# A change to a kernel

A Trainium2 kernel in raw Bass. Each change is traced through the code before it is run; then its result is given, and at the end why.

## The kernel

This version passes the check below. Parts that the changes do not touch are left out, as marked.

~~~python
from contextlib import ExitStack
import concourse.bass as bass
from concourse import mybir
F32 = mybir.dt.float32
BF16 = mybir.dt.bfloat16
I32 = mybir.dt.int32
ALU = mybir.AluOpType
ACT = mybir.ActivationFunctionType
AX = mybir.AxisListType
P = 128
SLOTS = 4
BSLOTS = 4
R = 6
# ... lines 14 to 17 left out
class Counter:
    def __init__(self, sem):
        self.sem = sem
        self.base = 0
    def at(self, n):
        return n + self.base
    def close(self, steps):
        self.base += steps
def gnn_kernel(nc, A, out):
    x_in = A["x"]
    N, D = x_in.shape
    E = A["src"].shape[0]
    T = -(-E // P)
    EP = P * T
    FULLP = E // T
    RESTE = E - FULLP * T
    assert D == 256 and T % SLOTS == 0 and N < 256 * 256
    ITERS = T // SLOTS
    AUX = 4
    DW = D + AUX
    HEAD = N + 1
    AGGR = -(-(HEAD + P) // P) * P
    BATCH = P * R
    NBATCH = N // BATCH
    REST = N - NBATCH * BATCH
    assert 0 < REST <= P
    NT = NBATCH * R + 1
    C2 = D // P
    ctx = ExitStack()
    with ctx:
        def sb(name, shape, dt=F32, stack=ctx):
            return stack.enter_context(nc.sbuf_tensor(name, shape, dt))
        def counter(name):
# ... lines 51 to 57 stand in the diff
        agg_s = dram("agg_s", [AGGR, D])
        x1 = dram("x1", [N, D])
        y1 = dram("y1", [N, D])
        x2 = dram("x2", [N, D])
        x3 = dram("x3", [N, DW])
        y3 = dram("y3", [N, D])
        att = dram("att", [N, 2])
        ident = sb("ident", [P, P])
        identb = sb("identb", [P, P], BF16)
        lower = sb("lower", [P, P])
        lowerb = sb("lowerb", [P, P], BF16)
        upper = sb("upper", [P, P])
        ones = sb("ones", [P, P])
        onesb = sb("onesb", [P, P], BF16)
        iota = sb("iota", [P, D], BF16)
        rel_iota = sb("rel_iota", [P, 96], BF16)
        part = sb("part", [P, 1])
        zero_b = sb("zero_b", [P, D], BF16)
        mats = {n: sb("w_" + n, [P, C2, D]) for n in ("wl", "wr", "root1", "root2", "l2", "g1", "g2")}
        rel_w = [sb(f"rel_w{i}", [96, 1024], BF16) for i in range(2)]
        bias3 = {n: sb("b_" + n, [3, D], BF16) for n in ("bl", "bias1", "bias2", "b2")}
# ... lines 79 to 88 left out
        for o, s in ((ed, "d"), (es, "s")):
            o.same = sb("same_" + s, [P, T])
            o.gather = sb("gather_" + s, [P, T], I32)
            o.scatter = sb("scatter_" + s, [P, T], I32)
            o.head = sb("head_" + s, [P, 1], I32)
# ... lines 94 to 100 left out
        ed.dst = sb("dst_idx", [P, T], I32)
# ... lines 102 to 104 left out
        load = [counter(f"load{i}") for i in range(4)]
        put_head = counter("put_head")
        stored = [counter(f"stored{i}") for i in range(BSLOTS)]
        idx_ready = [counter(f"idx_ready{k}") for k in range(SLOTS)]
        gathered = [counter(f"gathered{k}") for k in range(SLOTS)]
        scattered = [counter(f"scattered{k}") for k in range(SLOTS)]
        msg_ready = [counter(f"msg_ready{k}") for k in range(SLOTS)]
        acc_ready = [counter(f"acc_ready{k}") for k in range(SLOTS)]
        row_ready = [counter(f"row_ready{k}") for k in range(SLOTS)]
        relw_ready = [counter(f"relw_ready{k}") for k in range(SLOTS)]
        prod_ready = [counter(f"prod_ready{k}") for k in range(SLOTS)]
        turned = [counter(f"turned{k}") for k in range(SLOTS)]
        turned_sb = [counter(f"turned_sb{k}") for k in range(SLOTS)]
        product = [counter(f"product{k}") for k in range(SLOTS)]
# ... lines 119 to 125 left out
        chain = counter("chain")
        pe_step = counter("pe_step")
        act_step = counter("act_step")
        pool_step = counter("pool_step")
        ready = counter("ready")
        cleared = counter("cleared")
        own_step = counter("own_step")
        deviation = counter("deviation")
        def link(eng, ins):
            chain.close(1)
            ins.then_inc(chain.sem, 1)
            eng.wait_ge(chain.sem, chain.base)
        with ExitStack() as tmp:
# ... lines 139 to 149 left out
            tp = tmp.enter_context(nc.psum_tensor("tp", [P, 4, 512], F32))
# ... lines 151 to 155 left out
            block = tmp.enter_context(nc.Block())
            @block.sync
            def _(sp):
                loads = 0
                for i, n in enumerate(("L0_gnn_W_l", "L0_gnn_W_r")):
                    sp.dma_start(w_raw[:, i], A[n].rearrange("(c p) n -> p c n", p=P)).then_inc(load[0].sem, 16)
                    loads += 1
                for n, src in plain.items():
                    sp.dma_start(mats[n][:, :, :], A[src].rearrange("(c p) n -> p c n", p=P)).then_inc(load[0].sem, 16)
                    loads += 1
                for i, n in enumerate(("L3_gnn_att_src", "L3_gnn_att_dst")):
                    for c in range(C2):
                        sp.dma_start(att_col[:, i, c:c + 1], A[n][c * P:(c + 1) * P].rearrange("(p a) -> p a", a=1)).then_inc(load[0].sem, 16)
                        loads += 1
                sp.dma_start(b_l2[:, :], A["L2_gnn_b"].rearrange("(a d) -> a d", a=1).broadcast_to([P, D])).then_inc(load[0].sem, 16)
                sp.dma_start(b_g1[:, :], A["L3_gnn_b1"].rearrange("(a d) -> a d", a=1).broadcast_to([P, D])).then_inc(load[0].sem, 16)
                loads += 2
                for i in range(4):
                    for k in range(3):
                        sp.dma_start(b_raw[k:k + 1, i, :], b_dram[i].rearrange("(a d) -> a d", a=1)).then_inc(load[0].sem, 16)
                        loads += 1
                sp.wait_ge(pool_step.sem, 1)
                for i, n in enumerate(("L1_gnn_W1", "L1_gnn_W2")):
                    for k in range(3):
                        for j in range(4):
                            sp.dma_start(rel_raw[32 * k:32 * k + RELS, i, j * D:(j + 1) * D].rearrange("r (b o) -> r b o", o=4),
                                         A[n].rearrange("r b i o -> i r b o")[j]).then_inc(load[1].sem, 16)
# ... lines 183 to 185 left out
            def _(pool):
                pool.memset(rel_raw[:, :, :], 0.0).then_inc(pool_step.sem, 1)
                pool.memset(ones[:, :], 1.0)
                pool.memset(onesb[:, :], 1.0)
                pool.memset(eps_col[:, 0:1], EPS / 4)
                pool.memset(eps_col[:, 1:2], EPS)
                pool.memset(zero_b[:, :], 0.0)
                pool.iota(iota[:, :], [[1, D]], base=0, channel_multiplier=0, allow_small_or_imprecise_dtypes=True)
                pool.iota(rel_iota[:, :], [[0, 3], [1, 32]], base=0, channel_multiplier=0, allow_small_or_imprecise_dtypes=True)
                pool.iota(part[:, :], [[0, 1]], base=0, channel_multiplier=1, allow_small_or_imprecise_dtypes=True).then_inc(pool_step.sem, 1)
                pool.wait_ge(pool_step.sem, 2)
                pool.affine_select(ident[:, :], ones[:, :], [[-1, P]], ALU.is_equal, 0.0, base=0, channel_multiplier=1)
                pool.affine_select(identb[:, :], onesb[:, :], [[-1, P]], ALU.is_equal, 0.0, base=0, channel_multiplier=1)
                pool.affine_select(lower[:, :], ones[:, :], [[1, P]], ALU.is_gt, 0.0, base=0, channel_multiplier=-1)
                pool.affine_select(lowerb[:, :], onesb[:, :], [[1, P]], ALU.is_gt, 0.0, base=0, channel_multiplier=-1)
                pool.affine_select(upper[:, :], ones[:, :], [[-1, P]], ALU.is_gt, 0.0, base=0, channel_multiplier=1).then_inc(pool_step.sem, 1)
            pool_step.close(3)
            @block.vector
            def _(dve):
                dve.wait_ge(pool_step.sem, 3)
# ... lines 206 to 208 left out
                for k in range(2):
                    link(dve, dve.tensor_tensor(sel[:, 3 + k:4 + k], sel[:, 3 + k:4 + k], sel[:, 4 + k:5 + k], ALU.subtract))
                dve.wait_ge(load[0].sem, load[0].base)
                link(dve, dve.tensor_scalar(w_raw[:, :, :, :], w_raw[:, :, :, :], 0.5, None, ALU.mult))
                link(dve, dve.tensor_scalar(b_raw[:, 0, :], b_raw[:, 0, :], 0.5, None, ALU.mult))
                for i in range(2):
                    for c in range(C2):
                        link(dve, dve.tensor_scalar(att_bc[:, i, c, :], ones[:, :], att_col[:, i, c:c + 1], None, ALU.mult))
                ready.close(1)
                dve.nop().then_inc(ready.sem, 1)
                link(dve, dve.tensor_copy(b_part[:, 0], b_raw[:, :, :]))
                link(dve, dve.tensor_tensor(b_raw[:, :, :], b_raw[:, :, :], b_part[:, 0], ALU.subtract))
                link(dve, dve.tensor_copy(b_part[:, 1], b_raw[:, :, :]))
                link(dve, dve.tensor_tensor(b_raw[:, :, :], b_raw[:, :, :], b_part[:, 1], ALU.subtract))
                link(dve, dve.tensor_copy(b_part[:, 2], b_raw[:, :, :]))
                for i, n in enumerate(names):
# ... lines 225 to 228 left out
                dve.wait_ge(load[1].sem, load[1].base)
                link(dve, dve.tensor_copy(rel_hi[:, :, :], rel_raw[:, :, :]))
                link(dve, dve.tensor_tensor(rel_raw[:, :, :], rel_raw[:, :, :], rel_hi[:, :, :], ALU.subtract))
                link(dve, dve.tensor_copy(rel_mid[:, :, :], rel_raw[:, :, :]))
                link(dve, dve.tensor_tensor(rel_raw[:, :, :], rel_raw[:, :, :], rel_mid[:, :, :], ALU.subtract))
# ... lines 234 to 239 left out
                for i, o in enumerate((mats["wl"], mats["wr"], w2t)):
                    dve.wait_ge(pe_step.sem, 1 + i)
                    for c in range(C2):
                        link(dve, dve.tensor_copy(o[:, c, :], tp[:, c, 0:D]))
                dve.wait_ge(pe_step.sem, 4)
                link(dve, dve.tensor_copy(va[:, :], bc[:, 0, 0:D]))
                link(dve, dve.tensor_copy(vb[:, :], bc[:, 1, 0:D]))
            @block.tensor
            def _(pe):
                pe.wait_ge(ready.sem, ready.base)
                done = chain.base - 2 - 6
                srcs = (lambda j, c: w_raw[:, 0, j, c * P:(c + 1) * P],
                        lambda j, c: w_raw[:, 1, j, c * P:(c + 1) * P],
                        lambda j, c: mats["g2"][:, j, c * P:(c + 1) * P])
                for i, s in enumerate(srcs):
                    if i:
                        pe.wait_ge(chain.sem, done + 2 * i)
                    for j in range(C2):
                        for c in range(C2):
                            ins = pe.transpose(tp[:, c, j * P:(j + 1) * P], s(j, c), ident[:, :])
                    ins.then_inc(pe_step.sem, 1)
                pe.wait_ge(chain.sem, done + 6)
                for i in range(2):
                    for c in range(C2):
# ... lines 264 to 383 stand in the diff
            def _(act):
                for c in primed:
                    act.sem_inc(c.sem, 1)
                    c.close(1)
# ... lines 388 to 411 stand in the diff
                prv = sb("prv_" + name, [P, T, 4], F32, tmp)
                rec = sb("cur_" + name, [P, T, 4], F32, tmp)
                nxt = sb("nxt_" + name, [P, T, 4], F32, tmp)
                diag = sb("diag_" + name, [P, 2, P], F32, tmp)
                f1 = sb("f1_" + name, [P, T], F32, tmp)
                f2 = sb("f2_" + name, [P, T], F32, tmp)
                samen = sb("samen_" + name, [P, T], F32, tmp)
                end = sb("end_" + name, [P, T], F32, tmp)
                inhead = sb("inhead_" + name, [P, T], F32, tmp)
                intail = sb("intail_" + name, [P, T], F32, tmp)
                back = sb("back_" + name, [P, P], F32, tmp)
                sameC = sb("sameC_" + name, [P, C, T], F32, tmp)
                samenC = sb("samenC_" + name, [P, C, T], F32, tmp)
                V = sb("V_" + name, [P, C, T], F32, tmp)
                fwd = sb("fwd_" + name, [P, C * T], F32, tmp)
                bwd = sb("bwd_" + name, [P, C * T], F32, tmp)
                runs = sb("runs_" + name, [P, 2, C], F32, tmp)
                ph = tmp.enter_context(nc.psum_tensor("ph_" + name, [P, 2, 512], F32))
                pc = tmp.enter_context(nc.psum_tensor("pc_" + name, [P, 2, 512], F32))
                marks = {}
                block = tmp.enter_context(nc.Block())
                @block.sync
                def _(sp):
                    for t_, r0 in ((prv, 0), (rec, 1), (nxt, 2)):
                        sp.dma_start(t_[:, :, :].rearrange("p t f -> p (t f)"),
                                     src_dram[r0:r0 + EP, :].rearrange("(p t) f -> p (t f)", p=P)).then_inc(load[0].sem, 16)
                load[0].close(48)
                @block.vector
                def _(dve):
                    dve.wait_ge(load[0].sem, load[0].base)
                    key, first, last = rec[:, :, 0], rec[:, 0, 0:1], rec[:, T - 1, 0:1]
                    link(dve, dve.tensor_tensor(o.same[:, :], key, prv[:, :, 0], ALU.is_equal))
                    link(dve, dve.memset(o.same[:, 0:1], 0.0))
                    link(dve, dve.tensor_tensor(samen[:, :], key, nxt[:, :, 0], ALU.is_equal))
                    link(dve, dve.tensor_scalar(end[:, :], samen[:, :], -1.0, 1.0, ALU.mult, ALU.add))
                    link(dve, dve.memset(samen[:, T - 1:T], 0.0))
                    link(dve, dve.tensor_scalar(inhead[:, :], key, first, None, ALU.is_equal))
                    link(dve, dve.tensor_scalar(intail[:, :], key, last, None, ALU.is_equal))
                    link(dve, dve.tensor_copy(o.gather[:, :], rec[:, :, 1]))
                    link(dve, dve.tensor_scalar(f1[:, :], part[:, :].broadcast_to([P, T]), float(HEAD), None, ALU.add))
                    link(dve, dve.tensor_tensor(f1[:, :], f1[:, :], key, ALU.subtract))
                    link(dve, dve.tensor_tensor(f1[:, :], f1[:, :], inhead[:, :], ALU.mult))
                    link(dve, dve.tensor_tensor(f1[:, :], f1[:, :], key, ALU.add))
                    link(dve, dve.tensor_scalar(f2[:, :], end[:, :], -FAR, FAR, ALU.mult, ALU.add))
                    link(dve, dve.tensor_tensor(o.scatter[:, :], f1[:, :], f2[:, :], ALU.add))
                    link(dve, dve.tensor_tensor(f1[:, 0:1], first, nxt[:, T - 1, 0:1], ALU.is_equal))
# ... lines 458 to 460 left out
                    marks["diag"] = chain.base
                    dve.wait_ge(pe_step.sem, pe_step.at(1))
                    link(dve, dve.scalar_tensor_tensor(o.carry[:, :], ph[:, 0, 0:P], last, lower[:, :], ALU.is_equal, ALU.mult))
                    link(dve, dve.scalar_tensor_tensor(back[:, :], ph[:, 1, 0:P], first, upper[:, :], ALU.is_equal, ALU.mult))
# ... lines 465 to 478 left out
                    dve.wait_ge(pe_step.sem, pe_step.at(2))
# ... lines 480 to 501 left out
                def _(pe):
                    pe.wait_ge(chain.sem, marks["diag"])
                    pe.matmul(ph[:, 0, 0:P], ones[:, :], diag[:, 0, :], start=True, stop=True)
                    pe.matmul(ph[:, 1, 0:P], ones[:, :], diag[:, 1, :], start=True, stop=True).then_inc(pe_step.sem, 1)
                    pe.wait_ge(chain.sem, marks["runs"])
                    pe.matmul(pc[:, 0, 0:C], o.carry[:, :], runs[:, 0, :], start=True, stop=True)
                    pe.matmul(pc[:, 1, 0:C], back[:, :], runs[:, 1, :], start=True, stop=True).then_inc(pe_step.sem, 1)
# ... lines 509 to 530 left out
        def edge_pass(name, o, table, tw, agg, aw, weight, matrix=None, bias=None, rel=None, with_aux=False):
            n_pe = 3 if matrix is not None else 1
            GATHER_LEAD = SLOTS + 2 if matrix is not None else SLOTS
            with ExitStack() as tmp:
# ... lines 535 to 540 left out
                ps = tmp.enter_context(nc.psum_tensor("ps_" + name, [P, 8, 512], F32))
# ... lines 542 to 550 left out
                marks = {}
                block = tmp.enter_context(nc.Block())
                @block.gpsimd
                def _(pool):
                    def gather(i, k):
                        pool.wait_ge(idx_ready[k].sem, idx_ready[k].at(i + 1))
                        pool.nop(nofuse=True)
                        pool.indirect_dma_start(
                            out=rows[:, k, :], out_offset=None, in_=table[:, :],
                            in_offset=bass.IndirectOffsetOnAxis(ap=gidx[:, k:k + 1], axis=0),
                            bounds_check=N - 1, oob_is_err=False).then_inc(gathered[k].sem, 16)
                    def scatter(i, k):
                        pool.wait_ge(res_ready[k].sem, res_ready[k].at(i + 1))
                        pool.nop(nofuse=True)
                        pool.indirect_dma_start(
                            out=agg[:, :], out_offset=bass.IndirectOffsetOnAxis(ap=sidx[:, k:k + 1], axis=0),
                            in_=res[:, k, :], in_offset=None,
                            bounds_check=HEAD + P - 1, oob_is_err=False).then_inc(scattered[k].sem, 16)
                    all_tiles(pool, (GATHER_LEAD, gather), (0, scatter))
                    pool.wait_ge(ready.sem, ready.at(1))
                    pool.indirect_dma_start(
                        out=agg[:, :], out_offset=bass.IndirectOffsetOnAxis(ap=o.head[:, 0:1], axis=0),
                        in_=headrow[:, :], in_offset=None, bounds_check=N - 1, oob_is_err=False).then_inc(put_head.sem, 16)
                    pool.wait_ge(put_head.sem, put_head.at(16))
                @block.sync
                def _(sp):
                    for k in range(SLOTS):
                        sp.wait_ge(scattered[k].sem, scattered[k].at(16 * ITERS))
                    sp.dma_start(headrow[:, :], agg[HEAD:HEAD + P, :]).then_inc(load[0].sem, 16)
                @block.scalar
                def _(act):
                    def weigh(i, k):
                        act.wait_ge(gathered[k].sem, gathered[k].at(i * 16 + 16))
                        act.wait_ge(msg_used[k].sem, msg_used[k].at(i))
                        w = rows[:, k, D:D + 1] if weight is None else weight[:, bass.ds(i * SLOTS + k, 1)]
                        act.activation(msg[:, k, :], rows[:, k, 0:D], ACT.Copy, scale=w).then_inc(msg_ready[k].sem, 1)
                    def next_index(i, k):
                        act.wait_ge(msg_ready[k].sem, msg_ready[k].at(i))
                        act.copy(gidx[:, k:k + 1], o.gather[:, bass.ds(i * SLOTS + k, 1)]).then_inc(idx_ready[k].sem, 1)
                    def turn_out(i, k):
                        act.wait_ge(turned[k].sem, turned[k].at(i + 1))
                        act.wait_ge(*before_slot(product, k, i))
                        act.copy(accT[:, k % 2, :], turn_ps[:, k % 2, :]).then_inc(turned_sb[k].sem, 1)
                    if matrix is None:
                        all_tiles(act, (0, weigh), (SLOTS, next_index))
                    else:
                        all_tiles(act, (3, weigh), (SLOTS + 3, next_index), (0, turn_out))
                        act.wait_ge(pe_step.sem, pe_step.at(2))
                        act.copy(accT[:, 0, :], turn_ps[:, 0, :]).then_inc(act_step.sem, 1)
                @block.vector
                def _(dve):
                    link(dve, dve.memset(acc[:, :, :], 0.0))
                    def multiply(i, k):
# ... lines 604 to 606 left out
                        for h in range(2):
                            ins = dve.tensor_tensor(
# ... lines 609 to 613 left out
                    def add(i, k):
# ... lines 615 to 627 left out
                        ins = dve.scalar_tensor_tensor(acc[:, k, 0:D], acc[:, (k - 1) % SLOTS, 0:D], o.same[:, t], new, ALU.mult, ALU.add)
                        if with_aux:
                            ins = dve.scalar_tensor_tensor(acc[:, k, D:aw], acc[:, (k - 1) % SLOTS, D:aw], o.same[:, t],
                                                           aux[:, t, :].rearrange("p a f -> p (a f)"), ALU.mult, ALU.add)
                        ins.then_inc(acc_ready[k].sem, 1)
                    def finish(i, k):
# ... lines 634 to 638 left out
                        if bias is not None:
                            ins = dve.tensor_tensor(res[:, k, 0:D], out_ps[:, k % 2, :], bias[:, :], ALU.add)
                        else:
                            ins = dve.tensor_copy(res[:, k, 0:D], out_ps[:, k % 2, :])
# ... lines 643 to 662 left out
                def _(pe):
                    def turn(i, k):
                        pe.wait_ge(*before_slot(turned_sb, k, i))
                        pe.wait_ge(acc_ready[k].sem, acc_ready[k].at(i + 1))
                        for c in range(C2):
                            ins = pe.transpose(turn_ps[:, k % 2, c * P:(c + 1) * P], acc[:, k, c * P:(c + 1) * P], ident[:, :])
                        ins.then_inc(turned[k].sem, 1)
                    def multiply(i, k):
                        pe.wait_ge(*before_slot(row_ready, k, i))
                        pe.wait_ge(turned_sb[k].sem, turned_sb[k].at(i + 1))
                        for c in range(C2):
                            ins = pe.matmul(out_ps[:, k % 2, :], accT[:, k % 2, c * P:(c + 1) * P], matrix[:, c, :],
                                            start=(c == 0), stop=(c == C2 - 1))
                        ins.then_inc(product[k].sem, 1)
                    def spread(i, k):
                        pe.wait_ge(*before_slot(prod_ready, k, i))
                        for h in range(2):
                            ins = pe.matmul(rel_ps[:, 2 * (k % 2) + h, :], rel_hot[:, bass.ds((i * SLOTS + k) * P, P)],
                                            rel[:, h * 512:(h + 1) * 512], start=True, stop=True)
                        ins.then_inc(relw_ready[k].sem, 1)
                    def block_sum(i, k):
                        pe.wait_ge(*before_slot(acc_ready, k, i))
                        pe.wait_ge(prod_ready[k].sem, prod_ready[k].at(i + 1))
                        for j in range(4):
                            ins = pe.matmul(out_ps[:, k % 2, :], ident[:, :], prod[:, k % 2, j * D:(j + 1) * D], start=(j == 0), stop=(j == 3))
# ... lines 688 to 696 left out
                    if matrix is not None:
                        pe.wait_ge(turned_sb[SLOTS - 2].sem, turned_sb[SLOTS - 2].at(ITERS))
                        pe.wait_ge(chain.sem, marks["carried"])
                        for c in range(C2):
                            ins = pe.transpose(ps[:, 0, c * P:(c + 1) * P], carried[:, c * P:(c + 1) * P], ident[:, :])
# ... lines 702 to 704 left out
                        for c in range(C2):
                            ins = pe.matmul(ps[:, 3, 0:D], accT[:, 0, c * P:(c + 1) * P], matrix[:, c, :], start=(c == 0), stop=(c == C2 - 1))
# ... lines 707 to 748 left out
        def node_pass(name, ins, target, kind, matrix=None, bias=None):
# ... lines 750 to 754 left out
            with ExitStack() as tmp:
# ... lines 756 to 763 left out
                junk = sb(f"junk_{name}", [P, 2, R, 2, D], BF16, tmp) if kind == "gcn" else None
                xT = sb(f"xT_{name}", [P, 2, PAIRS, 512], F32, tmp)
                ps = tmp.enter_context(nc.psum_tensor("ps_" + name, [P, 8, 512], F32))
                turn_ps, out_ps = ps[:, 0:PAIRS, :], ps[:, PAIRS:2 * PAIRS, :]
                eps = eps_col[:, 0:1] if kind == "sage" else eps_col[:, 1:2]
                block = tmp.enter_context(nc.Block())
# ... lines 770 to 776 left out
                def _(sp):
                    def fetch(i, s, n, pp, r):
                        sp.wait_ge(batch_done[s].sem, batch_done[s].at(i))
                        sp.nop(nofuse=True)
                        for j, (a, w) in enumerate(ins):
                            sp.dma_start(inp[s][j][0:pp, 0:r, :].rearrange("p r d -> p (r d)"), view(a, n, pp, r)).then_inc(load[s].sem, 16)
                    batches(sp, (0, fetch))
                if matrix is not None:
                    @block.tensor
                    def _(pe):
# ... lines 787 to 812 left out
                def _(act):
# ... lines 814 to 856 left out
                def _(dve):
                    def join(i, s, n, pp, r):
# ... lines 859 to 865 left out
                        for g, m in pairs(r):
                            for q in range(2 * g, 2 * g + m):
                                w = dinv[0:pp, bass.ds(n * R + q, 1)] if kind == "gcn" else own[0:pp, s, q:q + 1]
                                last = dve.scalar_tensor_tensor(own_in[0:pp, q, 0:D], own_in[0:pp, q, 0:D], w, ag[0:pp, q, 0:D], ALU.mult, ALU.add)
                            last.then_inc(pre_ready[g].sem, 1)
                    def combine(i, s, n, pp, r):
# ... lines 872 to 880 left out
                        for g, m in pairs(r):
# ... lines 882 to 887 left out
                            if kind == "gcn":
                                for q in range(a, b):
                                    last = dve.scalar_tensor_tensor(us[0:pp, q, :], o_ps[:, q - a, :], dinv[0:pp, bass.ds(n * R + q, 1)],
# ... lines 891 to 903 left out
                        for g, m in pairs(r):
# ... lines 905 to 907 left out
                            for q in range(2 * g, 2 * g + m):
# ... lines 909 to 911 left out
                                for j, v in ((0, va), (1, vb)):
                                    last = dve.scalar_tensor_tensor(junk[0:pp, s % 2, q, j, :], us[0:pp, q, :], 0.0, v[0:pp, :], ALU.max, ALU.mult,
                                                                    accum_out=attb[0:pp, s, q, j:j + 1])
# ... lines 915 to 965 left out
        def one_hot_relations():
            with ExitStack() as tmp:
                hot = sb("hot_rel", [P, SLOTS, 96], BF16, tmp)
                ps = tmp.enter_context(nc.psum_tensor("ps_rel", [P, SLOTS, 1024], BF16))
                block = tmp.enter_context(nc.Block())
                @block.vector
                def _(dve):
                    with dve.Fori(0, ITERS) as i:
                        for k in range(SLOTS):
                            dve.wait_ge(turned[k].sem, turned[k].at(i))
                            dve.tensor_scalar(hot[:, k, :], rel_iota[:, :], ed.rel[:, bass.ds(i * SLOTS + k, 1)], None, ALU.is_equal).then_inc(msg_ready[k].sem, 1)
                @block.tensor
                def _(pe):
                    with pe.Fori(0, ITERS) as i:
                        for k in range(SLOTS):
                            pe.wait_ge(turned_sb[k].sem, turned_sb[k].at(i))
                            pe.wait_ge(msg_ready[k].sem, msg_ready[k].at(i + 1))
                            pe.transpose(ps[0:96, k, 0:P], hot[:, k, :], identb[:, :]).then_inc(turned[k].sem, 1)
                @block.scalar
                def _(act):
                    with act.Fori(0, ITERS) as i:
                        for k in range(SLOTS):
                            act.wait_ge(turned[k].sem, turned[k].at(i + 1))
                            act.copy(rel_hot[:, bass.ds((i * SLOTS + k) * P, P)], ps[0:96, k, 0:P]).then_inc(turned_sb[k].sem, 1)
# ... lines 990 to 992 left out
        def attention():
            BIG = 1e30
            with ExitStack() as tmp:
# ... lines 996 to 1002 left out
                ps = tmp.enter_context(nc.psum_tensor("ps_att", [P, 4, 512], F32))
# ... lines 1004 to 1006 left out
                def _(pool):
                    with pool.Fori(0, ITERS) as i:
                        for k in range(SLOTS):
                            pool.wait_ge(idx_ready[k].sem, idx_ready[k].at(i + 1))
                            pool.nop(nofuse=True)
                            for j in range(2):
                                pool.indirect_dma_start(
                                    out=rowa[:, k, j, :], out_offset=None, in_=att[:, :],
                                    in_offset=bass.IndirectOffsetOnAxis(ap=gidx[:, k, j:j + 1], axis=0),
                                    bounds_check=N - 1, oob_is_err=False).then_inc(gathered[k].sem, 16)
# ... lines 1017 to 1075 left out
                def _(act):
                    act.wait_ge(chain.sem, marks["sub"])
                    act.activation(e[:, :], e[:, :], ACT.Exp).then_inc(act_step.sem, 1)
                    act.activation(es_[:, :], es_[:, :], ACT.Exp).then_inc(act_step.sem, 1)
                @block.tensor
                def _(pe):
                    pe.wait_ge(chain.sem, marks["diag"])
                    for j in range(2):
                        ins = pe.matmul(ps[:, j, 0:P], ones[:, :], diag[:, j, :], start=True, stop=True)
                    ins.then_inc(pe_step.sem, 1)
                    pe.wait_ge(chain.sem, marks["sums"])
                    pe.matmul(ps[:, 2, 0:1], ed.carry[:, :], f[:, T - 1:T], start=True, stop=True, skip_group_check=True)
                    pe.matmul(ps[:, 2, 1:2], ed.back[:, :], b[:, 0:1], start=True, stop=True, skip_group_check=True).then_inc(pe_step.sem, 1)
# ... lines 1089 to 1128 left out
~~~

## The check

Each version is built for the chip and then run in the instruction-level simulator with its race detector on. The run must end, and the outputs must be finite and agree with the reference within bounds. A version can fail by a data race, a semaphore race, a deadlock, NaN or inf, wrong values, a read of memory that it has not written, or a refusal by the build. The simulator fills memory that was never written with NaN and refuses most reads of bytes that still belong to an earlier tile. The race detector takes semaphore waits and drains, with what follows from them, as order. Queue order serves between TensorE's matmuls and transposes, except in the row-tile case below; on another engine it does not order a compute instruction's write after an earlier compute instruction's read, whatever the distance. It also counts as data races, when nothing orders them, two engines on one PSUM bank and 32-partition quadrant, reads included; two matmuls from different row tiles of one tiling mode into one bank and quadrant; and two Pool instructions in which different Q7 cores both read or both write the same 16 partitions, the cores being counted from each operand's start partition. A wait on an engine's compute instruction covers its earlier compute instructions. Most reads of SBUF or PSUM bytes last written under another tensor's name are refused, padding included.

## Change 1, to the kernel above

~~~diff
--- before.py
+++ after.py
@@ -51,7 +51,8 @@
             return Counter(ctx.enter_context(nc.semaphore(name)))
         def dram(name, shape, dt=F32):
             return nc.dram_tensor(name, shape, dt, kind="Internal").ap()
-        sorted_lo = dram("sorted_lo", [EP + 2, 4])
+        sorted_lo = [dram(f"sorted_lo{j}", [EP + 2, 4]) for j in range(2)]
+        first_round = dram("first_round", [SLOTS + BSLOTS, 4])
         by_dst = dram("by_dst", [EP + 2, 4])
         by_src = dram("by_src", [EP + 2, 4])
         agg_d = dram("agg_d", [AGGR, DW])
@@ -264,120 +265,21 @@
                         ins = pe.matmul(bc[:, i, 0:D], att_bc[:, i, c, :], w2t[:, c, :], start=(c == 0), stop=(c == C2 - 1))
                 ins.then_inc(pe_step.sem, 1)
                 pe_step.close(4)
-        def sort_pass(name, columns, digit, target):
-            with ExitStack() as tmp:
-                rec = sb(f"rec_{name}", [P, T, 4], F32, tmp)
-                raw = sb(f"raw_{name}", [P, 3, T], I32, tmp)
-                key = sb(f"key_{name}", [P, T], I32, tmp)
-                dig_i = sb(f"digi_{name}", [P, T], I32, tmp)
-                dig = sb(f"dig_{name}", [P, T], F32, tmp)
-                hot = sb(f"hot_{name}", [P, SLOTS, D], BF16, tmp)
-                hist = sb(f"hist_{name}", [P, D], BF16, tmp)
-                total = sb(f"total_{name}", [P, D], F32, tmp)
-                place = sb(f"place_{name}", [P, D], F32, tmp)
-                junk = sb(f"junk_{name}", [P, D], F32, tmp)
-                rank = sb(f"rank_{name}", [P, SLOTS], F32, tmp)
-                to = sb(f"to_{name}", [P, SLOTS], I32, tmp)
-                out_rec = sb(f"outrec_{name}", [P, SLOTS, 4], F32, tmp)
-                ph = tmp.enter_context(nc.psum_tensor(f"ph_{name}", [P, 3, 512], F32))
-                n_load = 1 if columns is None else 2 * len(columns)
-                chain0 = {}
-                block = tmp.enter_context(nc.Block())
-                @block.sync
-                def _(sp):
-                    if columns is None:
-                        sp.dma_start(rec[:, :, :].rearrange("p t f -> p (t f)"),
-                                     sorted_lo[1:EP + 1, :].rearrange("(p t) f -> p (t f)", p=P)).then_inc(load[0].sem, 16)
-                    else:
-                        sp.wait_ge(ready.sem, ready.at(1))
-                        for i, src in enumerate(columns):
-                            sp.dma_start(raw[0:FULLP, i, :], src[0:FULLP * T].rearrange("(p t) -> p t", t=T)).then_inc(load[0].sem, 16)
-                            sp.dma_start(raw[FULLP:FULLP + 1, i, 0:RESTE], src[FULLP * T:E].rearrange("(a t) -> a t", a=1)).then_inc(load[0].sem, 16)
-                load[0].close(16 * n_load)
-                @block.vector
-                def _(dve):
-                    if columns is not None:
-                        dve.memset(raw[:, 1:3, :], 0)
-                        dve.memset(rec[:, :, 3:4], 0.0)
-                        dve.memset(raw[:, 0, :], N).then_inc(ready.sem, 1)
-                    dve.wait_ge(load[0].sem, load[0].base)
-                    for i in range(3 if columns is not None else 0):
-                        link(dve, dve.tensor_copy(rec[:, :, i], raw[:, i, :]))
-                    link(dve, dve.tensor_copy(key[:, :], rec[:, :, 0]))
-                    op, by = (ALU.bitwise_and, 255) if digit == 0 else (ALU.logical_shift_right, 8)
-                    link(dve, dve.tensor_scalar(dig_i[:, :], key[:, :], by, None, op))
-                    link(dve, dve.tensor_copy(dig[:, :], dig_i[:, :]))
-                    with dve.Fori(0, ITERS) as i:
-                        for k in range(SLOTS):
-                            dve.wait_ge(product[k].sem, product[k].at(i))
-                            dve.tensor_scalar(hot[:, k, :], iota[:, :], dig[:, bass.ds(i * SLOTS + k, 1)], None, ALU.is_equal).then_inc(msg_ready[k].sem, 1)
-                    dve.wait_ge(pe_step.sem, pe_step.at(1))
-                    link(dve, dve.tensor_copy(hist[:, :], ph[:, 0, 0:D]))
-                    chain0["hist"] = chain.base
-                    dve.wait_ge(pe_step.sem, pe_step.at(2))
-                    link(dve, dve.tensor_copy(total[:, :], ph[:, 2, 0:D]))
-                    link(dve, dve.tensor_tensor_scan(place[:, :], ones[:, 0:1].broadcast_to([P, D]), total[:, :], 0.0, ALU.mult, ALU.add))
-                    link(dve, dve.tensor_tensor(place[:, :], place[:, :], total[:, :], ALU.subtract))
-                    link(dve, dve.tensor_tensor(place[:, :], place[:, :], ph[:, 1, 0:D], ALU.add))
-                    with dve.Fori(0, ITERS) as i:
-                        for k in range(SLOTS):
-                            before_k = acc_ready[(k - 1) % SLOTS]
-                            dve.tensor_scalar(hot[:, k, :], iota[:, :], dig[:, bass.ds(i * SLOTS + k, 1)], None, ALU.is_equal).then_inc(turned[k].sem, 1)
-                            dve.wait_ge(turned[k].sem, turned[k].at(i + 1))
-                            dve.wait_ge(before_k.sem, before_k.at(i + (k > 0)))
-                            dve.scalar_tensor_tensor(junk[:, :], place[:, :], 1.0, hot[:, k, :], ALU.mult, ALU.mult, accum_out=rank[:, k:k + 1]).then_inc(turned_sb[k].sem, 1)
-                            dve.wait_ge(turned_sb[k].sem, turned_sb[k].at(i + 1))
-                            dve.tensor_tensor(place[:, :], place[:, :], hot[:, k, :], ALU.add).then_inc(acc_ready[k].sem, 1)
-                            dve.wait_ge(scattered[k].sem, scattered[k].at(i * 16))
-                            dve.tensor_copy(out_rec[:, k, :], rec[:, bass.ds(i * SLOTS + k, 1), :].rearrange("p a f -> p (a f)"))
-                            dve.tensor_scalar(to[:, k:k + 1], rank[:, k:k + 1], 1.0, None, ALU.add).then_inc(row_ready[k].sem, 1)
-                if columns is not None:
-                    ready.close(1)
-                @block.tensor
-                def _(pe):
-                    pe.matmul(ph[:, 0, 0:D], identb[:, :], zero_b[:, :], start=True, stop=False)
-                    with pe.Fori(0, ITERS) as i:
-                        for k in range(SLOTS):
-                            pe.wait_ge(msg_ready[k].sem, msg_ready[k].at(i + 1))
-                            pe.matmul(ph[:, 0, 0:D], identb[:, :], hot[:, k, :], start=False, stop=False).then_inc(product[k].sem, 1)
-                    pe.matmul(ph[:, 0, 0:D], identb[:, :], zero_b[:, :], start=False, stop=True).then_inc(pe_step.sem, 1)
-                    pe.wait_ge(chain.sem, chain0["hist"])
-                    pe.matmul(ph[:, 1, 0:D], lowerb[:, :], hist[:, :], start=True, stop=True)
-                    pe.matmul(ph[:, 2, 0:D], onesb[:, :], hist[:, :], start=True, stop=True).then_inc(pe_step.sem, 1)
-                @block.gpsimd
-                def _(pool):
-                    with pool.Fori(0, ITERS) as i:
-                        for k in range(SLOTS):
-                            pool.wait_ge(row_ready[k].sem, row_ready[k].at(i + 1))
-                            pool.nop(nofuse=True)
-                            pool.indirect_dma_start(
-                                out=target[:, :], out_offset=bass.IndirectOffsetOnAxis(ap=to[:, k:k + 1], axis=0),
-                                in_=out_rec[:, k, :], in_offset=None, bounds_check=EP, oob_is_err=False).then_inc(scattered[k].sem, 16)
-                    for k in range(SLOTS):
-                        pool.wait_ge(scattered[k].sem, scattered[k].at(16 * ITERS))
-                for k in range(SLOTS):
-                    product[k].close(ITERS); msg_ready[k].close(ITERS); acc_ready[k].close(ITERS)
-                    turned[k].close(ITERS); turned_sb[k].close(ITERS); row_ready[k].close(ITERS)
-                    scattered[k].close(16 * ITERS)
-                pe_step.close(2)
         primed_dma = scattered
         primed = [c for group in (idx_ready, msg_ready, acc_ready, row_ready, turned, turned_sb, product,
                                   pre_ready, relw_ready, prod_ready, batch_done, batch_out) for c in group]
         with ExitStack() as tmp:
-            zeros = sb("zeros", [P, 28 * DW], F32, tmp)
             edge_key = sb("edge_key", [1, 4], F32, tmp)
             block = tmp.enter_context(nc.Block())
-            Q = AGGR // P
-            assert Q % 28 == 0
             @block.vector
             def _(dve):
-                dve.memset(edge_key[:, :], -1.0)
-                dve.memset(zeros[:, :], 0.0).then_inc(ready.sem, 1)
+                dve.memset(edge_key[:, :], -1.0).then_inc(ready.sem, 1)
             @block.gpsimd
             def _(pool):
                 pool.wait_ge(ready.sem, ready.at(1))
+                for k, c in enumerate(primed_dma):
+                    pool.dma_start(first_round[k:k + 1, :], edge_key[:, :]).then_inc(c.sem, 16)
                 for c in primed_dma:
-                    pool.dma_start(sorted_lo[0:1, :], edge_key[:, :]).then_inc(c.sem, 16)
                     pool.wait_ge(c.sem, 16)
                     c.close(16)
             @block.scalar
@@ -388,24 +290,162 @@
             @block.sync
             def _(sp):
                 sp.wait_ge(ready.sem, ready.at(1))
-                for a, w in ((agg_d, DW), (agg_s, D)):
-                    v = a.rearrange("(p q r) d -> q p (r d)", p=P, r=28)
-                    for q in range(Q // 28):
-                        sp.dma_start(v[q], zeros[:, 0:28 * w]).then_inc(cleared.sem, 16)
-                for c in stored:
-                    sp.dma_start(sorted_lo[EP + 1:EP + 2, :], edge_key[:, :]).then_inc(c.sem, 16)
-                    sp.wait_ge(c.sem, 16)
-                    c.close(16)
+                for k, c in enumerate(stored):
+                    sp.dma_start(first_round[SLOTS + k:SLOTS + k + 1, :], edge_key[:, :]).then_inc(c.sem, 16)
                 for a in (by_dst, by_src):
                     for r in (0, EP + 1):
                         sp.dma_start(a[r:r + 1, :], edge_key[:, :]).then_inc(cleared.sem, 16)
-                sp.wait_ge(cleared.sem, cleared.at(16 * (2 * (Q // 28) + 4)))
-            cleared.close(16 * (2 * (Q // 28) + 4))
+                for c in stored:
+                    sp.wait_ge(c.sem, 16)
+                    c.close(16)
+                sp.wait_ge(cleared.sem, cleared.at(64))
+            cleared.close(64)
             ready.close(1)
-        sort_pass("d0", (A["dst"], A["src"], A["edge_type_16"]), 0, sorted_lo)
-        sort_pass("d1", None, 1, by_dst)
-        sort_pass("s0", (A["src"], A["dst"]), 0, sorted_lo)
-        sort_pass("s1", None, 1, by_src)
+        LISTS = 2
+        TURNS = SLOTS // LISTS
+        ORDER = [(t, j) for t in range(TURNS) for j in range(LISTS)]
+        Q = AGGR // P
+        assert T % TURNS == 0 and Q % 28 == 0
+        def sort_pass(name, digit, targets, clear, cw):
+            columns = ((A["dst"], A["src"], A["edge_type_16"]), (A["src"], A["dst"]))
+            with ExitStack() as tmp:
+                zeros = sb(f"zeros_{name}", [P, 28 * cw], F32, tmp)
+                rec = sb(f"rec_{name}", [P, LISTS, T, 4], F32, tmp)
+                raw = sb(f"raw_{name}", [P, 3, T], I32, tmp)
+                key = sb(f"key_{name}", [P, LISTS, T], I32, tmp)
+                dig_i = sb(f"digi_{name}", [P, LISTS, T], I32, tmp)
+                dig = sb(f"dig_{name}", [P, LISTS, T], F32, tmp)
+                hot = sb(f"hot_{name}", [P, SLOTS, D], BF16, tmp)
+                hist = sb(f"hist_{name}", [P, LISTS, D], BF16, tmp)
+                total = sb(f"total_{name}", [P, LISTS, D], F32, tmp)
+                place = sb(f"place_{name}", [P, LISTS, D], F32, tmp)
+                junk = sb(f"junk_{name}", [P, LISTS, D], F32, tmp)
+                rank = sb(f"rank_{name}", [P, SLOTS], F32, tmp)
+                to = sb(f"to_{name}", [P, SLOTS], I32, tmp)
+                out_rec = sb(f"outrec_{name}", [P, SLOTS, 4], F32, tmp)
+                ph = tmp.enter_context(nc.psum_tensor(f"ph_{name}", [P, LISTS, 3, 512], F32))
+                n_load = LISTS if digit else 6
+                ROUNDS = T // TURNS
+                marks = {}
+                block = tmp.enter_context(nc.Block())
+                @block.sync
+                def _(sp):
+                    if digit:
+                        for j in range(LISTS):
+                            sp.dma_start(rec[:, j, :, :].rearrange("p t f -> p (t f)"),
+                                         sorted_lo[j][1:EP + 1, :].rearrange("(p t) f -> p (t f)", p=P)).then_inc(load[0].sem, 16)
+                    else:
+                        sp.wait_ge(ready.sem, ready.at(1))
+                        for i, src in enumerate(columns[0]):
+                            sp.dma_start(raw[0:FULLP, i, :], src[0:FULLP * T].rearrange("(p t) -> p t", t=T)).then_inc(load[0].sem, 16)
+                            sp.dma_start(raw[FULLP:FULLP + 1, i, 0:RESTE], src[FULLP * T:E].rearrange("(a t) -> a t", a=1)).then_inc(load[0].sem, 16)
+                    sp.wait_ge(load[0].sem, load[0].at(16 * n_load))
+                    sp.wait_ge(pool_step.sem, pool_step.at(1))
+                    v = clear.rearrange("(p q r) d -> q p (r d)", p=P, r=28)
+                    for q in range(Q // 28):
+                        sp.dma_start(v[q], zeros[:, :]).then_inc(cleared.sem, 16)
+                    sp.wait_ge(cleared.sem, cleared.at(16 * (Q // 28)))
+                load[0].close(16 * n_load)
+                cleared.close(16 * (Q // 28))
+                @block.vector
+                def _(dve):
+                    if not digit:
+                        dve.memset(raw[:, 2, :], 0)
+                        dve.memset(rec[:, :, :, 3:4], 0.0)
+                        dve.memset(raw[:, 0:2, :], N).then_inc(ready.sem, 1)
+                    dve.wait_ge(load[0].sem, load[0].base)
+                    if not digit:
+                        for j in range(LISTS):
+                            for f, i in enumerate((j, 1 - j, 2)):
+                                link(dve, dve.tensor_copy(rec[:, j, :, f], raw[:, i, :]))
+                            link(dve, dve.tensor_scalar(rec[:, j, :, 1], rec[:, j, :, 1], float(N - 1), None, ALU.min))
+                    link(dve, dve.tensor_copy(key[:, :, :], rec[:, :, :, 0]))
+                    op, by = (ALU.logical_shift_right, 8) if digit else (ALU.bitwise_and, 255)
+                    link(dve, dve.tensor_scalar(dig_i[:, :, :], key[:, :, :], by, None, op))
+                    link(dve, dve.tensor_copy(dig[:, :, :], dig_i[:, :, :]))
+                    marks["records"] = chain.base
+                    def one_hot(i, t, j, c):
+                        k = j * TURNS + t
+                        dve.tensor_scalar(hot[:, k, :], iota[:, :], dig[:, j, bass.ds(i * TURNS + t, 1)], None, ALU.is_equal).then_inc(c[k].sem, 1)
+                    with dve.Fori(0, ROUNDS) as i:
+                        for t, j in ORDER:
+                            k = j * TURNS + t
+                            dve.wait_ge(product[k].sem, product[k].at(i))
+                            one_hot(i, t, j, msg_ready)
+                    dve.wait_ge(pe_step.sem, pe_step.at(1))
+                    link(dve, dve.tensor_copy(hist[:, :, :], ph[:, :, 0, 0:D]))
+                    marks["hist"] = chain.base
+                    dve.wait_ge(pe_step.sem, pe_step.at(2))
+                    link(dve, dve.tensor_copy(total[:, :, :], ph[:, :, 2, 0:D]))
+                    for j in range(LISTS):
+                        link(dve, dve.tensor_tensor_scan(place[:, j, :], ones[:, 0:1].broadcast_to([P, D]), total[:, j, :], 1.0, ALU.mult, ALU.add))
+                    link(dve, dve.tensor_tensor(place[:, :, :], place[:, :, :], total[:, :, :], ALU.subtract))
+                    link(dve, dve.tensor_tensor(place[:, :, :], place[:, :, :], ph[:, :, 1, 0:D], ALU.add))
+                    with dve.Fori(0, ROUNDS) as i:
+                        for t in range(TURNS):
+                            for j in range(LISTS):
+                                one_hot(i, t, j, turned)
+                            for j in range(LISTS):
+                                k, before = j * TURNS + t, acc_ready[j * TURNS + (t - 1) % TURNS]
+                                dve.wait_ge(turned[k].sem, turned[k].at(i + 1))
+                                dve.wait_ge(before.sem, before.at(i + (t > 0)))
+                                dve.wait_ge(relw_ready[k].sem, relw_ready[k].at(i))
+                                dve.scalar_tensor_tensor(junk[:, j, :], place[:, j, :], 1.0, hot[:, k, :], ALU.mult, ALU.mult, accum_out=rank[:, k:k + 1]).then_inc(turned_sb[k].sem, 1)
+                            for j in range(LISTS):
+                                k = j * TURNS + t
+                                dve.wait_ge(turned_sb[k].sem, turned_sb[k].at(i + 1))
+                                dve.tensor_tensor(place[:, j, :], place[:, j, :], hot[:, k, :], ALU.add).then_inc(acc_ready[k].sem, 1)
+                if not digit:
+                    ready.close(1)
+                @block.scalar
+                def _(act):
+                    act.wait_ge(chain.sem, marks["records"])
+                    with act.Fori(0, ROUNDS) as i:
+                        for t, j in ORDER:
+                            k = j * TURNS + t
+                            act.wait_ge(scattered[k].sem, scattered[k].at(i * 16))
+                            act.copy(out_rec[:, k, :], rec[:, j, bass.ds(i * TURNS + t, 1), :].rearrange("p a f -> p (a f)")).then_inc(row_ready[k].sem, 1)
+                            act.wait_ge(turned_sb[k].sem, turned_sb[k].at(i + 1))
+                            act.copy(to[:, k:k + 1], rank[:, k:k + 1]).then_inc(relw_ready[k].sem, 1)
+                @block.tensor
+                def _(pe):
+                    for j in range(LISTS):
+                        pe.matmul(ph[:, j, 0, 0:D], identb[:, :], zero_b[:, :], start=True, stop=False)
+                    with pe.Fori(0, ROUNDS) as i:
+                        for t, j in ORDER:
+                            k = j * TURNS + t
+                            pe.wait_ge(msg_ready[k].sem, msg_ready[k].at(i + 1))
+                            pe.matmul(ph[:, j, 0, 0:D], identb[:, :], hot[:, k, :], start=False, stop=False).then_inc(product[k].sem, 1)
+                    for j in range(LISTS):
+                        ins = pe.matmul(ph[:, j, 0, 0:D], identb[:, :], zero_b[:, :], start=False, stop=True)
+                    ins.then_inc(pe_step.sem, 1)
+                    pe.wait_ge(chain.sem, marks["hist"])
+                    for j in range(LISTS):
+                        pe.matmul(ph[:, j, 1, 0:D], lowerb[:, :], hist[:, j, :], start=True, stop=True)
+                        ins = pe.matmul(ph[:, j, 2, 0:D], onesb[:, :], hist[:, j, :], start=True, stop=True)
+                    ins.then_inc(pe_step.sem, 1)
+                @block.gpsimd
+                def _(pool):
+                    pool.memset(zeros[:, :], 0.0).then_inc(pool_step.sem, 1)
+                    with pool.Fori(0, ROUNDS) as i:
+                        for t, j in ORDER:
+                            k = j * TURNS + t
+                            pool.wait_ge(row_ready[k].sem, row_ready[k].at(i + 1))
+                            pool.wait_ge(relw_ready[k].sem, relw_ready[k].at(i + 1))
+                            pool.nop(nofuse=True)
+                            pool.indirect_dma_start(
+                                out=targets[j][:, :], out_offset=bass.IndirectOffsetOnAxis(ap=to[:, k:k + 1], axis=0),
+                                in_=out_rec[:, k, :], in_offset=None, bounds_check=EP, oob_is_err=False).then_inc(scattered[k].sem, 16)
+                    for k in range(SLOTS):
+                        pool.wait_ge(scattered[k].sem, scattered[k].at(16 * ROUNDS))
+                for k in range(SLOTS):
+                    for c in (product, msg_ready, acc_ready, turned, turned_sb, row_ready, relw_ready):
+                        c[k].close(ROUNDS)
+                    scattered[k].close(16 * ROUNDS)
+                pe_step.close(2)
+                pool_step.close(1)
+        sort_pass("lo", 0, sorted_lo, agg_d, DW)
+        sort_pass("hi", 1, (by_dst, by_src), agg_s, D)
         def prepare(o, src_dram, name, with_rel):
             C = RELS + 1 if with_rel else 1
             with ExitStack() as tmp:
~~~

### Trace

1. Hunks in order.
- Hunk 1: `sorted_lo` becomes two DRAM tensors, and `first_round` of 8 rows is added.
- Hunk 2a: the old `sort_pass` (four calls, 3 PSUM banks) goes away, and so does the shared `zeros` buffer.
- Hunk 2b: `scattered` is primed by DMAs into `first_round[k]`.
- Hunk 3a: `stored` is primed into rows 4 to 7, and `cleared` counts 64.
- Hunk 3b: the new `sort_pass` handles two lists at once. It uses slots `k = j*TURNS + t`, six PSUM banks, scalar-engine copies that raise `row_ready` and `relw_ready`, and clears `agg_d` or `agg_s` from its own `zeros_*`. It is called twice.

2. Priming. `edge_key` is set with `.then_inc(ready.sem, 1)`, and both DMA issuers wait `ready.at(1)`. Rows 0 to 3 come from Pool and rows 4 to 7 from SP, so no byte is written twice. Each `scattered` and `stored` semaphore gets 16 and is waited at 16, then closed at 16. `cleared` gets 2 arrays × 2 rows = 4 DMAs = 64, and `cleared.at(64)` asks for all of it. Rows 0 and EP+1 of `by_dst` and `by_src` still get -1. Rows 0 and EP+1 of `sorted_lo` are no longer written. The only read is `sorted_lo[j][1:EP+1, :]`, which stays clear of them.

3. Loading in pass "lo". Vector clears `raw[:, 2]`, `rec[..., 3:4]`, then `raw[:, 0:2] = N` with the increment on the last. SP waits `ready.at(1)`, which covers the two earlier memsets, then issues 3 × 2 = 6 DMAs, and `n_load` is 6. The same semaphore carries all six, but both waiters ask for the full 96. For "hi", two DMAs and `n_load = LISTS = 2`.

4. Field order. For j=0, `(j, 1 - j, 2)` is (0, 1, 2): key dst, other src, type. For j=1 it is (1, 0, 2): key src, other dst, type. Padding now has N in both columns; could that give an out-of-range gather row N? `tensor_scalar(rec[:, j, :, 1], ..., float(N - 1), None, ALU.min)` brings it to N-1, while the key keeps N. A padding record used to carry 0 there. Its key still steers it to aggregate row N, outside the node rows, so a different valid source row does not matter in the printed code. The readers in left-out lines cannot be checked.

5. Clearing. Pool writes `zeros`, incrementing `pool_step`, and SP waits `pool_step.at(1)` = 4 after `close(3)`. The rearranged view gives Q//28 slices of [128, 28*cw], the shape of `zeros`. SP waits for 16*(Q//28) in the same block, and both counters are closed. Pool's memset waits on nothing, so SP cannot hang there.

6. Histogram loop. Columns are `i*2 + t`; with ROUNDS = T/2 the trips cover 0 to T-1 for each list. Order of k is 0, 2, 1, 3 on both engines. Trip 0: `product[k].at(0)` is the primed 1, so it passes; the one-hot is written, `msg_ready` rises, the matmul adds into bank 3j. In a middle trip i the wait `product[k].at(i)` orders the rewrite of `hot[k]` after TensorE's read. Each list's accumulation has its own bank, so the two open groups cannot clear each other's written bits, which the Trainium skill's PSUM page says happens per bank and quadrant.

7. PSUM size and sharing. `[P, 2, 3, 512]` F32 is 12 KiB of 16 KiB. Vector reads banks 0 and 3 only after `pe_step.at(1)`, raised by the last matmul of both lists. TensorE then waits `marks["hist"]` before filling 1, 2, 4, 5, and vector waits `pe_step.at(2)` before reading those. `place` plus `ph[:, :, 1]` has a single PSUM input. No bank is shared in time.

8. Values. The scan starts at 1.0, so inclusive sum + 1 minus total is exclusive sum + 1, plus the lower-partition prefix. Rank therefore already equals row position + 1, which is why the old `to` add of 1.0 is replaced by a plain copy. Positions run 1 to EP, within `bounds_check=EP`. Fp32 integers of this size copy to I32 exactly.

9. Second vector loop, write after read on `hot`. Queue order is not enough here. Round i, t=0 rewrites slots 0 and 2; their last readers are the adds of round i-1, t=0, which raised `acc_ready[0]` and `acc_ready[2]`. At round i-1, t=1, `before.at(i-1+1)` waited for exactly those. Round i, t=1 rewrites slots 1 and 3; at round i, t=0, `before = acc_ready[j*2+1].at(i)` was already waited. Round 0 follows `pe_step.at(2)`, after TensorE's last read. Closed for first, middle and last trips.

10. Other operands of that loop. The rank instruction reads `hot` after `turned.at(i+1)` and `place` after `before`. `junk[:, j]` was last written by the preceding rank instruction, whose `turned_sb` was waited before its add. The add rewrites `place` after `turned_sb.at(i+1)`, so after that read. `rank[k]` is rewritten only after `relw_ready[k].at(i)`, raised by the scalar engine's copy of the previous round. Round 0 needs the primed 1, and `relw_ready` is in `primed`.

11. Scalar engine. Does it read `rec` too early? It waits `marks["records"]`, recorded before its block is traced. That chain value follows vector's load wait, the field copies and the memset of field 3. `out_rec[k]` and `to[k]` are rewritten after `scattered[k].at(i*16)`, so the earlier scatter is done with both. Pool waits `row_ready` and `relw_ready` at i+1, covering both operands of the DMA.

12. Deadlock and semaphore race. Vector's round i needs the scalar copy of round i-1, which needs `turned_sb` of round i-1 and the scatter of round i-2; that scatter needs older copies only. No cycle forms, and the engines use compatible orders. One DMA at a time is in flight per `scattered[k]`: the next needs `row_ready`, which follows the wait. All later increments of each `[k]` counter follow the waits on the previous value.

13. Closing counts. `product`, `msg_ready`, `acc_ready`, `turned`, `turned_sb`, `row_ready` and `relw_ready` each rise ROUNDS times; `scattered` by 16*ROUNDS; `pe_step` by 2; `pool_step` by 1. Every close matches. `relw_ready` now has a larger base in later passes, but visible waits go through `.at`. Total growth of `scattered` over two passes is 16T, as with the four old ones.

14. SBUF. T is not printed as a number, so no total can be formed. The sort needs about 68T bytes plus roughly 39 KB, and `prepare` with relations holds many more T-sized buffers, 72T plus 20·C·T. New operands are on legal engines and memories: no Pool or DMA operand lies in PSUM.

15. Weighing. No fault is found. The riskiest new access is vector's rewrite of `hot[:, k, :]` in the second loop without a wait beside it; the `before.at(i + (t > 0))` of the preceding turn closes it. Next is `rank` read by the scalar engine, closed by the `relw_ready` wait. The remaining risk is space and the unseen readers of padded records. The forecast is a pass.

Verdict before the run: it passes the check (chance of passing: 88 in 100).

### Result

The version passed the check.

## Why change 1 passed

A near version failed with a data race:

~~~text
RaceCondition: Single-core race (core 0)
WRITE(sorted_lo0) without proper synchronization with prior op WRITE(sorted_lo0) that updates stored0 to 16, but this WRITE only waited on stored0 >= 0. Both are SDMA packets (numbered per (queue, engine) ring, over the whole run, in the order their producers registered them): prior is packets on HWDGE queue of SP (qSPDynamicHW) engines 0 (#49 on engine 0); current is packets on HWDGE queue of SP (qSPDynamicHW) engines 0 (#50 on engine 0): same ring (engine 0), but no packet from #49 up to (not including) #50 carries DMB or WB, and a bit on the later packet itself orders nothing before it. Rem [cut]
[cut]
~~~

From that version to this one:

~~~diff
--- before.py
+++ after.py
@@ -53,4 +53,5 @@
             return nc.dram_tensor(name, shape, dt, kind="Internal").ap()
         sorted_lo = [dram(f"sorted_lo{j}", [EP + 2, 4]) for j in range(2)]
+        first_round = dram("first_round", [SLOTS + BSLOTS, 4])
         by_dst = dram("by_dst", [EP + 2, 4])
         by_src = dram("by_src", [EP + 2, 4])
@@ -277,6 +278,6 @@
             def _(pool):
                 pool.wait_ge(ready.sem, ready.at(1))
-                for c in primed_dma:
-                    pool.dma_start(sorted_lo[0][0:1, :], edge_key[:, :]).then_inc(c.sem, 16)
+                for k, c in enumerate(primed_dma):
+                    pool.dma_start(first_round[k:k + 1, :], edge_key[:, :]).then_inc(c.sem, 16)
                 for c in primed_dma:
                     pool.wait_ge(c.sem, 16)
@@ -290,6 +291,6 @@
             def _(sp):
                 sp.wait_ge(ready.sem, ready.at(1))
-                for c in stored:
-                    sp.dma_start(sorted_lo[0][EP + 1:EP + 2, :], edge_key[:, :]).then_inc(c.sem, 16)
+                for k, c in enumerate(stored):
+                    sp.dma_start(first_round[SLOTS + k:SLOTS + k + 1, :], edge_key[:, :]).then_inc(c.sem, 16)
                 for a in (by_dst, by_src):
                     for r in (0, EP + 1):
@@ -363,4 +364,5 @@
                     link(dve, dve.tensor_scalar(dig_i[:, :, :], key[:, :, :], by, None, op))
                     link(dve, dve.tensor_copy(dig[:, :, :], dig_i[:, :, :]))
+                    marks["records"] = chain.base
                     def one_hot(i, t, j, c):
                         k = j * TURNS + t
@@ -398,4 +400,5 @@
                 @block.scalar
                 def _(act):
+                    act.wait_ge(chain.sem, marks["records"])
                     with act.Fori(0, ROUNDS) as i:
                         for t, j in ORDER:
~~~

The easiest place to break is the priming of the `scattered` and `stored` semaphores. The change drops the wait that used to follow each DMA, so all four priming DMAs on a queue are issued before the first wait on any of them.

The near version pointed all four of SP's at `sorted_lo[0][EP + 1:EP + 2, :]`. Its message fits those lines: a WRITE(sorted_lo0), a prior WRITE(sorted_lo0) that raises `stored0` to 16, and packets #49 and #50 on one SP ring. The prior is the first `stored` priming, the only write to `sorted_lo[0]` that raises `stored0`; the current one is a later `stored` priming, by its packet number likely the second. The four Pool primings into `sorted_lo[0][0:1, :]` had the same shape; no message shows them.

The rule is in the message, which says the same ring orders nothing here. The Trainium skill's DMA page agrees that two DMAs through one engine are not ordered and that the completion semaphore is the only order. The old kernel kept one target row per queue but waited on `c.sem` before each next DMA.

Here `first_round[k:k + 1, :]` and `first_round[SLOTS + k:SLOTS + k + 1, :]` give eight separate rows, so no wait is needed between them. In the near version every priming write carried the same `edge_key`, and no printed line reads those two rows of `sorted_lo`, so wrong values on a chip from these writes are unlikely (not run).

The trace in hindsight. The forecast was right. Step 2 decided it: rows 0 to 3 from Pool and 4 to 7 from SP, "so no byte is written twice", which is the property the near version lacked. The near version also lacked the `marks["records"]` wait, so nothing ordered the scalar engine's first reads of `rec` after its filling; that is a second fault, which the printed part of the message does not report. Step 11 covers the added wait, and step 9's recount of `acc_ready` holds.

Step 14's "roughly 39 KB" is a little high: the sum is 38,432 bytes when `cw` is 260 (29,120 zeros, 2,048 `hot`, 1,024 `hist`, 6,144 for the three F32 buffers, 96 small). Nothing turned on it.

Steps 4 and 14 left doubts resting on left-out lines: readers of padded records, and SBUF space. The pass settles both for the check. Step 15 ranked the `hot` rewrite as riskiest; the near run failed at the priming instead.

To carry over. When a change issues several DMAs before waiting on any of them, check that their destinations are disjoint: a shared queue or ring does not order two writes to one row, even when they carry equal bytes.
